# A change to a kernel

A Trainium2 kernel in raw Bass. Each change is traced through the code before it is run; then its result is given, and at the end why.

## The inputs

From the reference program:

~~~python
kernel_name = 'mk_adaln_d1_jaxref_r8_40161d'
_drawn_inputs = setup_inputs
def setup_inputs(seed: int=0):
    np.random.seed(seed)
    _w = jnp.asarray
    def _L0_attn_setup():
        import jax, jax.numpy as jnp
        import numpy as np
        B, L, E, H = (4, 128, 128, 16)
        D = E // H
        SPARSITY = 0.4
        NEG_INF = jnp.float32(-1e+30)
        key = jax.random.key(seed)
        ks = jax.random.split(key, 8)
        s = 0.02
        return {'hidden_states': jax.random.normal(ks[0], (B, L, E), jnp.float32), 'qkv_w': jax.random.normal(ks[1], (3 * E, E), jnp.float32) * s, 'qkv_b': jax.random.normal(ks[2], (3 * E,), jnp.float32) * s, 'r_w1': jax.random.normal(ks[3], (E // 4, E), jnp.float32) * s, 'r_b1': jax.random.normal(ks[4], (E // 4,), jnp.float32) * s, 'r_w2': jax.random.normal(ks[5], (H, E // 4), jnp.float32) * s, 'r_b2': jax.random.normal(ks[6], (H,), jnp.float32) * s}
    _L0_attn_in = _L0_attn_setup()
    def _L0_ffn_setup():
        import jax, jax.numpy as jnp
        import numpy as np
        B, T, D, E = (4, 128, 128, 8)
        HD = 4 * D
        key = jax.random.key(seed)
        k1, k2, k3, k4 = jax.random.split(key, 4)
        std = 0.5 * D ** (-0.5)
        bound = 3.0 ** 0.5 * std
        x = jax.random.normal(k1, (B, T, D), dtype=jnp.float32)
        router_w = jax.random.normal(k2, (E, D), dtype=jnp.float32) * 0.02
        expert_fc = jax.random.uniform(k3, (E, D, HD), dtype=jnp.float32, minval=-bound, maxval=bound)
        expert_proj = jax.random.normal(k4, (E, D, HD), dtype=jnp.float32) * 0.02
        return {'x': x, 'router_w': router_w, 'expert_fc': expert_fc, 'expert_proj': expert_proj}
    _L0_ffn_in = _L0_ffn_setup()
    _L0_c = _w((lambda *s: np.random.randn(*s).astype(np.float32) * 0.05)(1, 128))
    _L0_wmod = _w((lambda *s: np.random.randn(*s).astype(np.float32) * 0.05)(128, 6 * 128) * 128 ** (-0.5))
    _d = {'L0_attn_hidden_states': _L0_attn_in['hidden_states'], 'L0_attn_qkv_w': _L0_attn_in['qkv_w'], 'L0_attn_qkv_b': _L0_attn_in['qkv_b'], 'L0_attn_r_w1': _L0_attn_in['r_w1'], 'L0_attn_r_b1': _L0_attn_in['r_b1'], 'L0_attn_r_w2': _L0_attn_in['r_w2'], 'L0_attn_r_b2': _L0_attn_in['r_b2'], 'L0_ffn_router_w': _L0_ffn_in['router_w'], 'L0_ffn_expert_fc': _L0_ffn_in['expert_fc'], 'L0_ffn_expert_proj': _L0_ffn_in['expert_proj'], 'L0_c': _L0_c, 'L0_wmod': _L0_wmod}
    _x0 = _d['L0_attn_hidden_states']
    _d['L0_attn_hidden_states'] = jax.random.normal(jax.random.fold_in(jax.random.key(seed), 1), (1, 2048, 128), dtype=_x0.dtype)
    del _x0
    return _d
def setup_inputs(seed=0):
    import zlib
    import numpy as np
    out = dict(_drawn_inputs(seed))
    spreads = {}
    factors = {'L0_attn_qkv_w': 8.0,
     'L0_attn_qkv_b': 8.0,
     'L0_attn_r_w1': 8.0,
     'L0_attn_r_b1': 8.0,
     'L0_attn_r_w2': 8.0}
    for name, (base, spread) in spreads.items():
        noise = np.random.default_rng([zlib.crc32(name.encode()), seed]).standard_normal(out[name].shape)
        drawn = base * np.exp(spread * noise) if base else spread * noise
        out[name] = jnp.asarray(drawn.astype(out[name].dtype))
    for name, factor in factors.items():
        out[name] = (out[name] * factor).astype(out[name].dtype)
    return out
~~~

## The kernel

This version passes the check below. Parts that the changes do not touch are left out, as marked.

~~~python
import itertools
from contextlib import ExitStack
import concourse.bass as bass
from concourse import mybir
P = 128
F32 = mybir.dt.float32
BF16 = mybir.dt.bfloat16
FP16 = mybir.dt.float16
I32 = mybir.dt.int32
U32 = mybir.dt.uint32
ALU = mybir.AluOpType
ACT = mybir.ActivationFunctionType
AX = mybir.AxisListType
L = 2048
E = 128
H = 16
D = E // H
KEEP = int(L * 0.4)
NT = L // P
NP = H // 2
RH = E // 4
EPS = 1e-5
REM = KEEP - 6 * P
GAP = P - REM
BLOCKS = 7
SHARED = 3
STEPS = 13
EVEN_ORDER = [0, 1, 2, 4, 5, 6, 3]
ODD_ORDER = [3, 0, 1, 2, 4, 5, 6]
NOT_KEPT = 1023.0
PARTS = 3
KROWS = 6 * D
SROWS = KROWS + PARTS
SUNITS = 64
TURNED = [4, 5, 6, 0, 1, 2]
STEP_COLUMN = [TURNED.index(x) for x in EVEN_ORDER[:6]] + [6] + [7 + TURNED.index(x) for x in ODD_ORDER[1:]]
SCORE_COLS = [[(3 * P, 6 * P + REM), (0, 3 * P)], [(10 * P, 13 * P), (6 * P + GAP, 10 * P)]]
LEAD = 46
UNITS = list(range(SUNITS))
for after, kind in ((55, "turn_k"), (54, "turn_m_even"), (22, "turn_m_odd"), (16, "index"), (8, "turn_o")):
    UNITS.insert(after + 1, kind)
RING = 3
FIRST_UNITS = [kind for kind in UNITS if kind != "turn_o"]
FIRST_UNITS.insert(FIRST_UNITS.index(SUNITS - LEAD), "turn_second_k")
EARLY = 7
NE = 8
HD = 4 * E
SLOT_TILES = NT + NE
assert len(UNITS) % RING == 0
ROUNDS = 11
CHUNKS = 8
CT = L // CHUNKS
def constants():
    import numpy as np
    p = np.arange(P)
    cols = {}
    cols["ident"] = np.eye(P)
    cols["same_head"] = (p[:, None] % H == p[None, :] % H)
    cols["before"] = (p[:, None] % H == p[None, :] % H) & (p[:, None] // H < p[None, :] // H)
    cols["place"] = np.broadcast_to(p, (P, P))
    u, js = np.arange(NT) // CHUNKS, np.arange(NT) % CHUNKS
    cols["token"] = (CT * js + P * u)[None, :] + p[:, None]
    cols["blocks"] = np.broadcast_to(EVEN_ORDER + ODD_ORDER, (P, 2 * BLOCKS))
    add = np.zeros((P, NP, STEPS))
    for i in range(NP):
        add[:, i, :6] = 2 * i
        add[:, i, 7:] = 2 * i + 1
        add[:, i, 6] = np.where(p < REM, 2 * i, np.where(p >= GAP, 2 * i + 1, 1 << 20))
    cols["row_add"] = add.reshape(P, -1)
    lo = np.where(p % H % 2 == 0, SHARED * P + REM, SHARED * P)
    cols["gap_from"] = lo[:, None]
    holds = ((p < REM) | (p >= GAP))
    cols["holds"] = holds[:, None]
    cols["number"] = P * np.arange(NT)[None, :] + p[:, None]
    cols["lower"] = (p[:, None] < p[None, :])
    cols["expert"] = np.broadcast_to(np.repeat(np.arange(NE), NT) - NE, (P, NE * NT))
    cols["slot_tile"] = np.broadcast_to(np.repeat(np.arange(SLOT_TILES), NE), (P, SLOT_TILES * NE))
    st = np.zeros((ROUNDS + 1, 4))
    for r in range(ROUNDS):
        st[r] = np.arange(4) * (2.0 ** -4) * 4.0 ** -r
    cols["steps"] = np.broadcast_to(st.reshape(1, -1), (P, 4 * (ROUNDS + 1)))
# ... lines 82 to 87 left out
def has(i, step):
    return not isinstance(i, int) or 0 <= i + step < NP
def product(engine, factor, i):
    return factor * i if isinstance(i, int) else engine.snap(factor * i)
def build(nc, x, w_q, w_kv, b_q, b_kv, w_r1, b_r1, w_r2, b_r2, c_col, wmod, w_route, w_fc, w_proj, const, out):
    _, at = constants()
    NCONST = const.shape[1]
    q_parts_dram = nc.dram_tensor("q_parts_dram", (H, PARTS, D, L), BF16, kind="Internal").ap()
    kv_dram = nc.dram_tensor("kv_dram", (L * H, 2 * D), F32, kind="Internal").ap()
    slots_dram = nc.dram_tensor("slots_dram", (SLOT_TILES * P, E + 1), F32, kind="Internal").ap()
    with ExitStack() as ctx:
        def sb(name, shape, dt=F32):
            return ctx.enter_context(nc.sbuf_tensor(name, shape, dt))
        def ps(name, shape, dt=F32):
            return ctx.enter_context(nc.psum_tensor(name, shape, dt))
        def sem(name):
            return ctx.enter_context(nc.semaphore(name))
        X = sb("X", [P, NT, E])
        C = sb("C", [P, NCONST])
        WQ = sb("WQ", [P, E])
        WKV = sb("WKV", [P, 2 * E])
# ... lines 109 to 111 left out
        WMOD = sb("WMOD", [P, 6 * E])
        BQ = sb("BQ", [P, 1])
        BKV = sb("BKV", [P, 2 * E])
        BR1 = sb("BR1", [P, 1])
        BR2 = sb("BR2", [P, 1])
        ccol = sb("ccol", [P, 1])
        csig = sb("csig", [P, 1])
        silu = sb("silu", [P, 1])
        silu_b = sb("silu_b", [P, P])
        ones = sb("ones", [P, P])
        eps = sb("eps", [P, 1])
        warmed = sb("warmed", [P, 1])
        mod_col = sb("mod_col", [P, 6])
        one_ca = sb("one_ca", [P, 1])
# ... lines 126 to 129 left out
        XN = sb("XN", [P, NT, E])
        HT = sb("HT", [P, SLOT_TILES * P])
# ... lines 132 to 134 left out
        QBUF = sb("QBUF", [P, 3 * L + PARTS * L // 2])
        QF = QBUF[:, 0:L]
        QR = QBUF[:, L:3 * L].rearrange("p (a l) -> p a l", a=2)
        QP = QBUF[:, 3 * L:].bitcast(BF16).rearrange("p (a l) -> p a l", a=PARTS)
        WE = QBUF[:, 0:NE * 2 * HD].rearrange("p (n c) -> p n c", n=NE)
        KV = sb("KV", [P, NT, 2 * E])
# ... lines 141 to 151 left out
        need = sb("need", [P, 2])
        row_of = sb("row_of", [P, NT, H])
        block_of = sb("block_of", [P, NT, H])
        place16 = sb("place16", [P, P], FP16)
        ABUF = sb("ABUF", [P, 2 * L])
        rows_pool = sb("rows_pool", [P, NT])
        rows_act = sb("rows_act", [P, NT])
        pair_columns = sb("pair_columns", [P, 2, 2, NT * BLOCKS], FP16)
        apart = sb("apart", [P, NT, P], FP16)
        A1 = ABUF[:, :].bitcast(FP16).rearrange("p (b e t q) -> p b e t q", b=2, e=2, t=NT)
        B1 = sb("B1", [P, H, NT, BLOCKS], FP16)
        idx = sb("idx", [P, 2, STEPS], I32)
        G = sb("G", [P, 2, STEPS, 2 * D])
        KR = sb("KR", [P, 2, 2, STEPS, D])
        KS = sb("KS", [P, 2, STEPS, 64], BF16)
        RS = sb("RS", [P, 2, P], BF16)
        VS = sb("VS", [P, 2, STEPS, 32])
        KTM = sb("KTM", [P, 2, STEPS * P], BF16)
        KTE = sb("KTE", [P, 2, STEPS * P], BF16)
        QSM = sb("QSM", [P, 2, L], BF16)
        QSE = sb("QSE", [P, 2, L], BF16)
        identb = sb("identb", [P, P], BF16)
        tile_max = sb("tile_max", [P, 2, SUNITS])
        NM = sb("NM", [P, 3, 2 * NT])
        SM = sb("SM", [P, 2, PARTS, NT], BF16)
        MT = sb("MT", [PARTS * NT, 2, P], BF16)
        PR = sb("PR", [P, 2, L])
# ... lines 179 to 182 left out
        OS = sb("OS", [P, 512])
        REC = sb("REC", [P, 4, 4, 2])
        AT = sb("AT", [P, NT, E])
# ... lines 186 to 190 left out
        WROUTE = sb("WROUTE", [P, NE])
# ... lines 192 to 194 left out
        LM = sb("LM", [P, 4, NT])
        LE = KTM[:, 0, 0:2 * 6 * P].bitcast(F32).rearrange("p (a c) -> p a c", a=6)
        OH = sb("OH", [P, NE, NT])
        OHB = sb("OHB", [P, NE * NT], BF16)
        TOT = sb("TOT", [P, NE, NT])
        CUM = sb("CUM", [P, 1 + NE * NT])
        EN = sb("EN", [P, 6, NE])
        ENI = sb("ENI", [P, 2, NE], I32)
        SLB = sb("SLB", [P, NE, NT])
        SLC = sb("SLC", [P, NE, NT])
# ... lines 205 to 207 left out
        TE = KTM[:, 1, 0:2 * SLOT_TILES * NE].bitcast(F32).rearrange("p (s e) -> p s e", e=NE)
        TEF = sb("TEF", [P, SLOT_TILES])
        TEI = sb("TEI", [P, SLOT_TILES + 1], I32)
# ... lines 211 to 213 left out
        GAT = KV[:, :, 0:E]
        WB = QSM[:, :, :].bitcast(F32)
        RELU = QSE[:, :, :].bitcast(F32)
        RL, R2 = RELU[:, 0, :].rearrange("p (a c) -> p a c", a=2), RELU[:, 1, :].rearrange("p (a c) -> p a c", a=2)
        WFC, WPROJ = WB[:, :, 0:HD], WB[:, :, HD:]
        HS = KV[:, :, :].rearrange("p t c -> p (t c)")[:, 0:SLOT_TILES * (E + 1)].rearrange("p (t e) -> p t e", e=E + 1)
        H2T = AT[:, :, :].rearrange("p t e -> p (t e)")
        YS = PR[:, :, :].rearrange("p a c -> p (a c)")[:, 0:SLOT_TILES * P].rearrange("p (t e) -> p t e", e=E)
        ST = ps("ST", [P, 2, 1024])
        SC = ps("SC", [P, RING, 512])
        OP = ps("OP", [P, 512])
        MP, MI = SC[:, 1, :], SC[:, 2, :]
        def bank(pos):
            return SC[:, pos % RING, :]
        def bank16(pos):
            return SC[:, pos % RING, :].bitcast(BF16)
        def cc(name):
            a, b = at[name]
            return C[:, a:b]
        ident, same_head, before = cc("ident"), cc("same_head"), cc("before")
# ... lines 234 to 240 left out
        kv_biased = sem("kv_biased")
        warm = sem("warm")
        w_in = sem("w_in")
        wr2_zero = sem("wr2_zero")
# ... lines 245 to 281 left out
        onehot_odd = sem("onehot_odd")
        apart_ready = sem("apart_ready")
        paced = sem("paced")
        turning = sem("turning")
# ... lines 286 to 352 left out
        LEAD_UNITS = list(range(36)) + ["turn_m_even"] + list(range(36, LEAD))
# ... lines 354 to 371 left out
            def load_q(dst, i, par, loaded):
                for e in range(2):
                    src = q_parts_dram[bass.ds(2 * i + e, 1), :, :, :].rearrange("h a d l -> (h a d) l")
                    for row, n in ((0, 3), (3, 2), (5, 1)):
                        sp.dma_start(dst[64 * e + D * row:64 * e + D * (row + n), par, :],
                                     src[0:D * n, :]).then_inc(loaded, 16)
            def m_rows(i, par, e):
                sp.wait_ge([mt_even, mt_odd][e], i + 1)
                dst = QSE[64 * e + KROWS:64 * e + SROWS, par, :].rearrange("a (t q) -> a t q", q=P)
                sp.dma_start(dst, MT[:, e, :]).then_inc([mrow_even, mrow_odd][e], 16)
            def feed(i, b):
                if has(i, 1):
                    if has(i, -1):
                        sp.wait_ge(st_filled, 2 * STEPS * i)
                    load_q(QSE, i + 1, 1 - b, [qse_even, qse_odd][1 - b])
                m_rows(i, b, 1)
                if has(i, 2):
                    sp.wait_ge(s_filled, SUNITS * (i + 1))
                    load_q(QSM, i + 2, b, [qsm_even, qsm_odd][b])
                if has(i, 1):
                    m_rows(i + 1, 1 - b, 0)
# ... lines 393 to 412 left out
        def _(pool):
# ... lines 414 to 450 left out
            def add_bias(n):
                pool.wait_ge(kv_ready, n + 1)
                kv2 = KV[:, 2 * n:2 * n + 2, :]
                nc.gpsimd.tensor_tensor(kv2, kv2, BKV[:, :].rearrange("p (a c) -> p a c", a=1).to_broadcast([P, 2, 2 * E]),
                                        ALU.add).then_inc(kv_biased, 1)
# ... lines 456 to 465 left out
            def onehot(i, b):
                pool.wait_ge(idx_mm, i - 1)
                pool.wait_ge(prep_ready, i)
                pool.sem_inc(paced, 1)
                nc.gpsimd.tensor_copy(rows_pool[:, :], row_of[:, :, bass.ds(2 * i, 1)].rearrange("p t a -> p (t a)"))\
                    .then_inc(places_taken, 1)
                pool.wait_ge(places_taken, i - 2)
                pool.sem_inc(paced, 1)
                for t in range(NT):
                    last = nc.gpsimd.tensor_scalar(A1[:, b, 0, t, :], place16[:, :], rows_pool[:, t:t + 1], None, ALU.is_equal)
                last.then_inc(onehot_ready, 1)
            def gathers(i, b, steps=range(STEPS), fetched=gathered):
                pool.wait_ge(idx_ready, i + 1)
                if has(i, -1):
                    pool.wait_ge(v_ready, i)
                    pool.sem_inc(paced, 1)
                for s in steps:
                    pool.indirect_dma_start(
                        G[:, b, s, :], None, kv_dram,
                        bass.IndirectOffsetOnAxis(ap=idx[:, b, s:s + 1].bitcast(U32), axis=0),
                        bounds_check=L * H - 1, oob_is_err=False).then_inc(fetched, 16)
            def prep(i, b, s0=0, s1=STEPS):
                if s1 < STEPS:
                    pool.wait_ge(gathered_early, 16 * EARLY)
                else:
                    pool.wait_ge(gathered, 16 * (STEPS * (i + 1) - EARLY))
                pool.sem_inc(paced, 1)
                steps_done = 6 if s0 else 6 * i + 4 if has(i, -1) else 0
                k = G[:, b, s0:s1, 0:D]
                if has(i, -2):
                    pool.wait_ge(ktr_done, i - 1)
                    pool.sem_inc(paced, 1)
                def rep(ap, n):
                    return ap.rearrange("p s (a d) -> p s a d", a=1).to_broadcast([P, s1 - s0, n, D])
                def stack(c, n):
                    return KS[:, b, s0:s1, D * c:D * (c + n)].rearrange("p s (a d) -> p s a d", a=n)
# ... lines 502 to 523 left out
                nc.gpsimd.tensor_copy(RS[64:128, b, 64:128], KS[64:128, b, 6, :])\
                    .then_inc(prep_early if s1 < STEPS else prep_ready, 1)
            def prep_v(i, b):
                pool.wait_ge(prep_ready, i + 1)
# ... lines 528 to 550 left out
            def prepare(i, b):
                gathers(i, b)
                prep(i, b)
                if has(i, 1):
                    onehot(i + 1, 1 - b)
                prep_v(i, b)
            with pool.Fori(2, NP - 3, 2) as i:
                prepare(i, 0)
                prepare(i + 1, 1)
            for i in range(NP - 2, NP):
                prepare(i, i % 2)
            pool.wait_ge(gate_ready, 1)
            pool.wait_ge(o_norm, 2 * (NP - 1))
            for g in range(4):
                nc.gpsimd.tensor_tensor(GAT[:, 4 * g:4 * g + 4, 0:E - 2 * D], AT[:, 4 * g:4 * g + 4, 0:E - 2 * D],
                                        gate[:, 0:1, 0:E - 2 * D].to_broadcast([P, 4, E - 2 * D]), ALU.mult)\
                    .then_inc(gated, 1)
            pool.wait_ge(slot_ready, 1)
            pool.wait_ge(slots_zero, 16)
            for t in range(NT):
                pool.indirect_dma_start(
                    slots_dram, bass.IndirectOffsetOnAxis(ap=slot[:, t:t + 1].bitcast(U32), axis=0), XN2[:, t, :], None,
                    bounds_check=SLOT_TILES * P - 1, oob_is_err=False).then_inc(scattered, 16)
            pool.wait_ge(owner_ready, 1)
            pool.wait_ge(out_in, 16)
            for n in range(SLOT_TILES):
                pool.wait_ge(y_ready, n + 1)
                pool.indirect_dma_start(
                    out[0], bass.IndirectOffsetOnAxis(ap=owner[:, n:n + 1].bitcast(U32), axis=0), YS[:, n, :], None,
                    bounds_check=L - 1, oob_is_err=False, compute_op=ALU.add).then_inc(added, 16)
        @block.scalar
        def _(act):
            act.dma_start(ccol[:, :], c_col).then_inc(mod_in, 16)
            act.dma_start(WMOD[:, :], wmod).then_inc(mod_in, 16)
            act.wait_ge(mod_in, 32)
            nc.scalar.activation(csig[:, :], ccol[:, :], ACT.Sigmoid).then_inc(silu_ready, 1)
            for g in range(4):
                act.wait_ge(stats_ready, 8 * g + 8)
                nc.scalar.activation(std[:, 4 * g:4 * g + 4], mv[:, 4 * g:4 * g + 4, 1], ACT.Sqrt,
                                     bias=eps[:, 0:1]).then_inc(std_ready, 1)
            nc.scalar.activation(warmed[:, 0:1], ccol[:, :], ACT.Sigmoid).then_inc(warm, 1)
            act.wait_ge(wr2_zero, 3)
            act.dma_start(slots_dram.rearrange("(t p) e -> p t e", p=P),
                          zeros[:, :].rearrange("p (a e) -> p a e", a=1).to_broadcast([P, SLOT_TILES, E + 1]))\
               .then_inc(slots_zero, 16)
            act.wait_ge(mod_ready, 2)
            for g in range(4):
                act.wait_ge(xt_done, g + 1)
                nc.scalar.activation(HT[:, 512 * g:512 * g + 512], ST[:, g // 2, 512 * (g % 2):512 * (g % 2) + 512],
                                     ACT.Identity, bias=mod_col[:, 0:1], scale=one_ca[:, 0:1])\
                    .then_inc(ht_ready, 1)
            act.wait_ge(w_in, 16 * 9)
            act.wait_ge(h1_done, 1)
            nc.scalar.activation(H1[:, :], SC[:, 0, :], ACT.Relu, bias=BR1[:, 0:1]).then_inc(h1_ready, 1)
            act.wait_ge(logit_done, 1)
            nc.scalar.activation(logit_sigmoid[:, :], SC[:, 1, 0:CT], ACT.Sigmoid, bias=BR2[:, 0:1]).then_inc(score0, 1)
            act.wait_ge(score0, 1)
            nc.scalar.activation(raw_score[:, :], logit_sigmoid[:, :], ACT.Sigmoid).then_inc(score0, 1)
            for g in range(4):
                act.wait_ge(q_done, g + 1)
                src = ST[:, g // 2, 512 * (g % 2):512 * (g % 2) + 512]
                nc.scalar.activation(QF[:, 512 * g:512 * g + 512], src, ACT.Identity, bias=BQ[:, 0:1])\
                    .then_inc(q_ready, 1)
                nc.scalar.activation(QP[:, 0, 512 * g:512 * g + 512], src, ACT.Identity, bias=BQ[:, 0:1])\
                    .then_inc(q_ready, 1)
            act.wait_ge(warm, 1)
            nc.scalar.activation(warmed[:, 0:1], ccol[:, :], ACT.Exp).then_inc(warm, 1)
            for n in range(NT // 2):
                act.wait_ge(kv_done, n + 1)
                nc.scalar.activation(KV[:, 2 * n:2 * n + 2, :].rearrange("p t c -> p (t c)"),
                                     [OP[:, :], MI][n % 2], ACT.Copy).then_inc(kv_ready, 1)
                if n == 2:
                    act.wait_ge(qpart_p, 1)
                    nc.scalar.activation(QP[:, 1, :], QR[:, 0, :], ACT.Copy).then_inc(qpart_a, 1)
            act.wait_ge(qpart_p, 2)
            nc.scalar.activation(QP[:, 2, :], QR[:, 1, :], ACT.Copy).then_inc(qpart_a, 1)
            def copy_kt(i, b, pos):
                act.wait_ge(ktr_done, i + 1)
                turned = bank16(pos) if has(i, -1) else OP[:, :].bitcast(BF16)
                nc.scalar.activation(KTM[64:128, b, 6 * P:13 * P], turned[64:128, 0:7 * P], ACT.Copy)\
                    .then_inc(kt_odd, 1)
            def copy_o(i):
                act.wait_ge(pv_done, STEPS * (i + 1))
                if has(i, -1):
                    act.wait_ge(otr_done, i)
                nc.scalar.activation(OS[:, :], OP[:, :], ACT.Copy).then_inc(o_copied, 1)
            KT_STEP = UNITS.index("turn_k") * STEPS // len(UNITS)
            def take_columns(i, b):
                act.wait_ge(onehot_odd, i)
                act.wait_ge(idx_mm, i - 1)
                nc.scalar.activation(rows_act[:, :], row_of[:, :, bass.ds(2 * i + 1, 1)].rearrange("p t a -> p (t a)"), ACT.Copy)\
                    .then_inc(rA_ready, 1)
                nc.scalar.activation(pair_columns[:, b, :, :], B1[:, bass.ds(2 * i, 2), :, :].rearrange("p e t c -> p e (t c)"),
                                     ACT.Copy).then_inc(bp_ready, 1)
                act.wait_ge(rA_ready, i - 1)
            def distances(i, b, t):
                places = rows_act[:, t:t + 1] if has(i, -2) else row_of[:, t, 2 * i + 1:2 * i + 2]
                nc.scalar.activation(apart[:, t, :], place16[:, :], ACT.Abs, scale=-1.0, bias=places)\
                    .then_inc(apart_ready, 1)
            def onehot_of_distances(i, b):
                act.wait_ge(apart_ready, NT * (i + 1))
                if has(i, -2):
                    act.wait_ge(idx_mm, i - 1)
                nc.scalar.activation(A1[:, b, 1, :, :], apart[:, :, :], ACT.Relu, scale=-1.0, bias=ones[:, 0:1])\
                    .then_inc(onehot_odd, 1)
            act.wait_ge(pos_ready, 2)
            for i in range(2):
                if i:
                    act.wait_ge(onehot_odd, i)
                for t in range(NT):
                    distances(i, i, t)
                onehot_of_distances(i, i)
            act.wait_ge(onehot_ready, 4)
            take_columns(2, 0)
            for t in range(NT):
                distances(2, 0, t)
            onehot_of_distances(2, 0)
            copy_kt(0, 0, 2)
            def weights(i, b):
                steps_before, halves_before = product(act, STEPS, i), product(act, 2 * STEPS, i)
                for s in range(STEPS):
                    for half in range(2):
                        act.wait_ge(st_filled, halves_before + 2 * s + half + 1)
                        if has(i, -1) or s >= 2:
                            act.wait_ge(pv_done, steps_before + s - 1)
                        nc.scalar.activation(PR[:, (b + s) % 2, 1024 * half:1024 * half + 1024], ST[:, half, :], ACT.Exp,
                                             scale=float(D) ** -0.5).then_inc(exp_done, 1)
                        if half == 0 and s == KT_STEP and has(i, 2):
                            copy_kt(i + 2, b, UNITS.index("turn_k"))
                    second = FIRST_UNITS.index("turn_second_k")
                    if not has(i, -1) and s == second * STEPS // len(UNITS):
                        copy_kt(1, 1, second)
                    if s == 0 and has(i, -1):
                        copy_o(i - 1)
                    if has(i, 3):
                        if s == 0:
                            take_columns(i + 3, 1 - b)
                        if 1 <= s <= NT // 2:
                            distances(i + 3, 1 - b, 2 * s - 2)
                            distances(i + 3, 1 - b, 2 * s - 1)
                        if s == NT // 2 + 1:
                            onehot_of_distances(i + 3, 1 - b)
            weights(0, 0)
            with act.Fori(1, NP - 4, 2) as i:
                weights(i, 1)
                weights(i + 1, 0)
# ... lines 697 to 699 left out
            def turned2(g):
                act.wait_ge(xt2_done, g + 1)
                nc.scalar.activation(H2T[:, 512 * g:512 * g + 512], ST[:, g // 2, 512 * (g % 2):512 * (g % 2) + 512],
                                     ACT.Identity, bias=mod_col[:, 3:4], scale=one_cb[:, 0:1])\
                    .then_inc(h2_ready, 1)
            for g in range(4):
                act.wait_ge(stats2_ready, 8 * g + 8)
                nc.scalar.activation(std[:, 4 * g:4 * g + 4], mv[:, 4 * g:4 * g + 4, 1], ACT.Sqrt,
                                     bias=eps[:, 0:1]).then_inc(std2_ready, 1)
                if g:
                    turned2(g - 1)
# ... lines 711 to 713 left out
            for q in range((SLOT_TILES + 3) // 4):
                n = min(4, SLOT_TILES - 4 * q)
                act.wait_ge(hst_done, q + 1)
                nc.scalar.activation(HT[:, 512 * q:512 * q + P * n], ST[:, q % 2, 0:P * n],
                                     ACT.Identity, bias=mod_col[:, 3:4], scale=one_cb[:, 0:1])\
                    .then_inc(hst_ready, 1)
            def squared_relu(n, b):
                act.wait_ge(up_done, n + 1)
                if not isinstance(n, int) or n >= 2:
                    act.wait_ge(down_done, n - 1)
                nc.scalar.activation(RL[:, b, :], SC[:, b, :], ACT.Relu).then_inc(relu_done, 1)
                act.wait_ge(relu_done, n + 1)
                nc.scalar.activation(R2[:, b, :], RL[:, b, :], ACT.Square).then_inc(sq_done, 1)
# ... lines 727 to 732 left out
        def _(dve):
            v = nc.vector
            next_step = itertools.count(1).__next__
            v.memset(ones[:, :], 1.0).then_inc(dve_step, 1)
            dve.wait_ge(dve_step, next_step())
            v.memset(eps[:, :], EPS).then_inc(dve_step, 1)
            dve.wait_ge(dve_step, next_step())
            def statistics(g):
                dve.wait_ge(x_in[g], 16)
                for t in range(4 * g, 4 * g + 4):
                    v.bn_stats(stats[:, t, :], X[:, t, :]).then_inc(stats_ready, 1)
                for t in range(4 * g, 4 * g + 4):
                    dve.wait_ge(stats_ready, 8 * g + t - 4 * g + 1)
                    v.bn_aggr(mv[:, t, :], stats[:, t, :]).then_inc(stats_ready, 1)
            def normalize1(g):
                dve.wait_ge(std_ready, g + 1)
                v.reciprocal(rstd[:, 4 * g:4 * g + 4], std[:, 4 * g:4 * g + 4]).then_inc(dve_step, 1)
                dve.wait_ge(dve_step, next_step())
                for t in range(4 * g, 4 * g + 4):
                    v.tensor_scalar(XN[:, t, :], X[:, t, :], mv[:, t, 0:1], rstd[:, t:t + 1], ALU.subtract,
                                    ALU.mult).then_inc(xn_ready, 1)
            statistics(0)
            statistics(1)
            dve.wait_ge(silu_ready, 1)
            v.tensor_tensor(silu[:, :], ccol[:, :], csig[:, :], ALU.mult).then_inc(dve_step, 1)
            dve.wait_ge(dve_step, next_step())
            v.tensor_scalar(silu_b[:, :], ones[:, :], silu[:, 0:1], None, ALU.mult).then_inc(silu_ready, 1)
            normalize1(0)
            statistics(2)
# ... lines 762 to 766 left out
            dve.wait_ge(mod_ready, 1)
            v.tensor_scalar(one_ca[:, :], mod_col[:, 1:2], 1.0, None, ALU.add).then_inc(mod_ready, 1)
            normalize1(3)
            v.tensor_scalar(one_cb[:, :], mod_col[:, 4:5], 1.0, None, ALU.add).then_inc(dve_step, 1)
            dve.wait_ge(dve_step, next_step())
            g_ps = OP[:, P:3 * P]
# ... lines 773 to 792 left out
            dve.wait_ge(dve_step, next_step())
            v.tensor_copy(place16[:, :], cc("place")).then_inc(dve_step, 1)
            dve.wait_ge(dve_step, next_step())
            v.tensor_copy(identb[:, :], ident).then_inc(init_dve, 1)
            dve.wait_ge(score0, 2)
            v.tensor_scalar(scores_r[:, :], raw_score[:, :], 0.5, None, ALU.max).then_inc(dve_step, 1)
            dve.wait_ge(dve_step, next_step())
            v.tensor_scalar(candidate[:, 0, :], steps[:, 0:4], 0.5, None, ALU.add).then_inc(dve_step, 1)
            dve.wait_ge(dve_step, next_step())
            for r in range(ROUNDS):
                for k in range(3):
                    v.tensor_scalar(count_scratch[:, k, :], scores_r[:, :], candidate[:, r, k + 1:k + 2], None, ALU.is_ge, ALU.add,
                                    accum_out=counts[:, r, k:k + 1]).then_inc(search_dve, 1)
                if r + 1 <= ROUNDS:
                    v.tensor_scalar(next_from[:, r, :], steps[:, 4 * (r + 1):4 * (r + 2)], candidate[:, r, 0:1], None,
                                    ALU.add).then_inc(dve_step, 1)
                    dve.wait_ge(dve_step, next_step())
                dve.wait_ge(search_pe, r + 1)
                v.tensor_scalar(reach_scratch[:, r, :], SC[:, r % 2, 0:3], KEEP - 0.5, None, ALU.is_ge, ALU.add,
                                accum_out=reached[:, r:r + 1]).then_inc(dve_step, 1)
                dve.wait_ge(dve_step, next_step())
# ... lines 814 to 816 left out
            T = candidate[:, ROUNDS, 0:1]
            v.tensor_scalar(above[:, :], scores_r[:, :], T, None, ALU.is_gt, ALU.add, accum_out=totals[:, 0:1])\
                .then_inc(sel_pe, 1)
            v.tensor_scalar(ties[:, :], scores_r[:, :], T, None, ALU.is_equal, ALU.add, accum_out=totals[:, 1:2])\
                .then_inc(sel_pe, 1)
            dve.wait_ge(sel_pe, 2)
            v.tensor_tensor_scan(SG[:, :], ones[:, 0:1].to_broadcast([P, CT]), above[:, :], 0.0, ALU.mult, ALU.add)\
                .then_inc(dve_step, 1)
            dve.wait_ge(dve_step, next_step())
            v.tensor_tensor_scan(SE[:, :], ones[:, 0:1].to_broadcast([P, CT]), ties[:, :], 0.0, ALU.mult, ALU.add)\
                .then_inc(dve_step, 1)
            dve.wait_ge(dve_step, next_step())
# ... lines 829 to 850 left out
            dve.wait_ge(dve_step, next_step())
            v.tensor_scalar(W5[:, :], W1[:, :], NOT_KEPT, None, ALU.add).then_inc(pos_ready, 1)
            dve.wait_ge(pos_done, 2)
            v.tensor_copy(place_int[:, :], MP[:, 0:CT]).then_inc(dve_step, 1)
# ... lines 855 to 858 left out
            dve.wait_ge(dve_step, next_step())
            v.tensor_copy(row_of[:, :, :].rearrange("p t h -> p (t h)"), row_int[:, :]).then_inc(pos_ready, 1)
            v.tensor_copy(block_of[:, :, :].rearrange("p t h -> p (t h)"), block_int[:, :]).then_inc(pos_ready, 1)
            def index(i, b, pos):
                dve.wait_ge(idx_mm, i + 1)
                if has(i, -2):
                    dve.wait_ge(gathered, 16 * (STEPS * (i - 1) - EARLY))
                v.scalar_tensor_tensor(idx[:, b, :], bank(pos)[:, 0:STEPS], float(H),
                                       row_add[:, bass.ds(STEPS * i, STEPS)],
                                       ALU.mult, ALU.add).then_inc(idx_ready, 1)
            def maximum(b, u, pos, units_before):
                e, half = u // 32, u % 2
                a, z = SCORE_COLS[e][half]
                dve.wait_ge(s_filled, units_before + u + 1)
                v.tensor_reduce(tile_max[:, b, u:u + 1], bank(pos)[:, 0:z - a], AX.X, ALU.max)\
                    .then_inc(s_reduced, 1)
# ... lines 875 to 886 left out
                        .then_inc(m_chain, 1)
                    dve.wait_ge(m_chain, k + 2 * part + 3)
                v.tensor_copy(SM[:, e, 2, :], NM[:, 2, 0:NT]).then_inc([m_split_even, m_split_odd][e], 1)
            def copy_mt(i, e, pos):
                dve.wait_ge([mtr_even, mtr_odd][e], i + 1)
                if has(i, -1):
                    dve.wait_ge([mrow_even, mrow_odd][e], 16 * i)
                v.tensor_copy(MT[:, e, :], bank16(pos)[0:PARTS * NT, 0:P]).then_inc([mt_even, mt_odd][e], 1)
            def copy_kt(i, b, pos):
                if has(i, -1):
                    dve.wait_ge(ktr_done, i + 1)
                else:
                    dve.wait_ge(ktr_early, 1)
                v.tensor_copy(KTM[0:64, b, 0:7 * P], bank16(pos)[0:64, 0:7 * P]).then_inc(kt_even, 1)
            def copy_kte(i, b):
                dve.wait_ge(kt_odd, i + 1)
                dve.wait_ge(kt_even, i + 1)
                if has(i, -2):
                    dve.wait_ge(st_filled, 2 * STEPS * (i - 1))
                v.tensor_copy(KTE[:, b, :], KTM[:, b, :]).then_inc(kte_ready, 1)
            def normalize(i, pos):
                dve.wait_ge(otr_done, i + 1)
                t = bank(pos).rearrange("p (b g c) -> p b g c", b=4, g=4)
                if has(i, -1):
                    dve.wait_ge(o_norm, 2 * i)
                v.reciprocal(REC[:, :, :, :], t[:, :, :, D::16]).then_inc(rec_ready, 1)
                dve.wait_ge(rec_ready, i + 1)
                for e in range(2):
                    dst = AT[:, :, bass.ds(2 * D * i + D * e, D)].rearrange("p (g b) d -> p b g d", g=4)
                    v.tensor_tensor(dst, t[:, :, :, 16 * e:16 * e + D],
                                    REC[:, :, :, e:e + 1].to_broadcast([P, 4, 4, D]), ALU.mult)\
                        .then_inc(o_norm, 1)
            def onehot(i, b):
                for t in range(NT):
                    last = v.tensor_scalar(A1[:, b, 0, t, :], place16[:, :], row_of[:, t, 2 * i:2 * i + 1], None,
                                           ALU.is_equal)
                last.then_inc(onehot_ready, 1)
            def columns(h0, h1):
                for h in range(h0, h1):
                    e = h % 2
                    v.tensor_tensor(B0[:, h, :, :], block_of[:, :, h:h + 1].to_broadcast([P, NT, BLOCKS]),
                                    blocks[:, BLOCKS * e:BLOCKS * (e + 1)].rearrange("p (a n) -> p a n", a=1)
                                    .to_broadcast([P, NT, BLOCKS]), ALU.is_equal).then_inc(b_parts, 1)
                dve.wait_ge(b_parts, h1)
                last = v.tensor_tensor(B1[:, h0:h1, :, :], B0[:, h0:h1, :, :],
                                       token.rearrange("p (a t b) -> p a t b", a=1, b=1)
                                       .to_broadcast([P, h1 - h0, NT, BLOCKS]), ALU.mult)
                last.then_inc(onehot_ready, 1)
            dve.wait_ge(pos_ready, 3)
            columns(0, 2)
            onehot(0, 0)
            index(0, 0, 0)
            onehot(1, 1)
            columns(2, H)
            index(1, 1, 1)
            dve.wait_ge(idx_mm, 1)
            onehot(2, 0)
            copy_kt(0, 0, 2)
            for n, kind in enumerate(LEAD_UNITS):
                if kind == "turn_m_even":
                    copy_mt(0, 0, n)
                else:
                    if kind == 32:
                        split_max(0, 0, 0)
                    if kind == 40:
                        copy_kte(0, 0)
                    maximum(0, kind, n, 0)
            def pair(i, b):
                units = product(dve, SUNITS, i)
                last_pair = not has(i, 1)
                for pos, kind in enumerate(UNITS if has(i, -1) else FIRST_UNITS):
                    if kind == "turn_o":
                        normalize(i - 1, pos)
# ... lines 960 to 971 left out
                    elif kind == "turn_k":
                        if has(i, 2):
                            copy_kt(i + 2, b, pos)
                    else:
                        u = LEAD + kind
                        if u < SUNITS:
                            maximum(b, u, pos, units)
# ... lines 979 to 996 left out
            def statistics2(g):
                for t in range(4 * g, 4 * g + 4):
                    v.bn_stats(stats[:, t, :], X2[:, t, :]).then_inc(stats2_ready, 1)
                for t in range(4 * g, 4 * g + 4):
                    dve.wait_ge(stats2_ready, 8 * g + t - 4 * g + 1)
                    v.bn_aggr(mv[:, t, :], stats[:, t, :]).then_inc(stats2_ready, 1)
            def normalize2(g):
                dve.wait_ge(std2_ready, g + 1)
                v.reciprocal(rstd[:, 4 * g:4 * g + 4], std[:, 4 * g:4 * g + 4]).then_inc(tail_step, 1)
                dve.wait_ge(tail_step, next_tail())
                for t in range(4 * g, 4 * g + 4):
                    v.tensor_scalar(XN2[:, t, 0:E], X2[:, t, :], mv[:, t, 0:1], rstd[:, t:t + 1], ALU.subtract,
                                    ALU.mult).then_inc(xn2_ready, 1)
# ... lines 1010 to 1024 left out
            def te(ap):
                return ap.rearrange("p (t e) -> p t e", e=NE)
            def bc(ap):
                return ap.rearrange("p (t a) -> p t a", a=1).to_broadcast([P, NT, NE])
            LG = OP[:, 0:NT * NE]
# ... lines 1030 to 1040 left out
            dve.wait_ge(tail_step, next_tail())
            v.tensor_tensor(te(LE[:, 3, :]), te(LE[:, 2, :]), bc(LM[:, 3, :]), ALU.is_equal).then_inc(tail_step, 1)
            dve.wait_ge(tail_step, next_tail())
            expert = cc("expert").rearrange("p (e t) -> p t e", e=NE)
# ... lines 1045 to 1047 left out
            dve.wait_ge(tail_step, next_tail())
            v.tensor_tensor(OH[:, :, :].rearrange("p e t -> p t e"), expert, bc(slotF[:, :]), ALU.is_equal)\
                .then_inc(tail_step, 1)
            dve.wait_ge(tail_step, next_tail())
            v.tensor_copy(OHB[:, :], OH[:, :, :].rearrange("p e t -> p (e t)")).then_inc(oh_ready, 1)
            dve.wait_ge(rank_done, 1)
            RANK = OP[:, 0:P]
            v.tensor_copy(TOT[:, :, :].rearrange("p e t -> p (e t)"), OP[:, P:2 * P]).then_inc(tail_step, 1)
            dve.wait_ge(tail_step, next_tail())
            v.tensor_tensor_scan(CUM[:, 1:], ones[:, 0:NE * NT], TOT[:, :, :].rearrange("p e t -> p (e t)"), 0.0,
                                 ALU.mult, ALU.add).then_inc(tail_step, 1)
            dve.wait_ge(tail_step, next_tail())
# ... lines 1060 to 1062 left out
            dve.wait_ge(tail_step, next_tail())
            v.tensor_scalar(EN[:, 1, :], EN[:, 0, :], P - 1.0, None, ALU.add).then_inc(tail_step, 1)
            dve.wait_ge(tail_step, next_tail())
            v.tensor_copy(ENI[:, 0, :], EN[:, 1, :]).then_inc(tail_step, 1)
# ... lines 1067 to 1070 left out
            dve.wait_ge(tail_step, next_tail())
            v.tensor_tensor_scan(EN[:, 3, :], ones[:, 0:NE], EN[:, 2, :], 0.0, ALU.mult, ALU.add)\
                .then_inc(tail_step, 1)
            dve.wait_ge(tail_step, next_tail())
# ... lines 1075 to 1096 left out
            dve.wait_ge(tail_step, next_tail())
            v.tensor_scalar(TEI[:, 0:SLOT_TILES], TEF[:, :], NE - 1.0, None, ALU.min).then_inc(tile_ready, 1)
            dve.wait_ge(tile_ready, 1)
            dve.wait_ge(we_in, 32)
# ... lines 1101 to 1103 left out
            def load_expert(n, b):
                dve.reg_load(expert_reg[b], TEI[0:1, bass.ds(n, 1)])
            def take_fc(n, b, e):
                if not isinstance(n, int):
                    dve.wait_ge(up_done, n - 1)
                v.tensor_copy(WFC[:, b, :], WE[:, bass.ds(e, 1), 0:HD].rearrange("p a c -> p (a c)"))\
                    .then_inc(fc_ready, 1)
            def take_proj(n, b, e):
                if not isinstance(n, int):
                    dve.wait_ge(down_done, n - 1)
                v.tensor_copy(WPROJ[:, b, :], WE[:, bass.ds(e, 1), HD:].rearrange("p a c -> p (a c)"))\
                    .then_inc(proj_ready, 1)
            def gated_result(n, b):
                dve.wait_ge(down_done, n + 1)
                v.tensor_tensor(YS[:, bass.ds(n, 1), :].rearrange("p a e -> p (a e)"), ST[:, b, 0:E], gate[:, 1, :],
                                ALU.mult).then_inc(y_ready, 1)
# ... lines 1120 to 1135 left out
        def _(pe):
# ... lines 1137 to 1160 left out
            def q_chunk(g):
                mm(ST[:, g // 2, 512 * (g % 2):512 * (g % 2) + 512], WQ[:, :], HT[:, 512 * g:512 * g + 512],
                   start=True, stop=True).then_inc(q_done, 1)
            def kv(n):
                if n >= 2:
                    pe.wait_ge(kv_ready, n - 1)
                to = [OP[:, :], MI][n % 2]
                for t in range(2):
                    last = mm(to[:, 2 * E * t:2 * E * t + 2 * E], HT[:, P * (2 * n + t):P * (2 * n + t) + P], WKV[:, :],
                              start=True, stop=True)
                last.then_inc(kv_done, 1)
            pe.wait_ge(score0, 2)
            for r in range(ROUNDS):
                pe.wait_ge(search_dve, 3 * (r + 1))
                mm(SC[:, r % 2, 0:3], same_head16[:, :], counts[:, r, :], start=True, stop=True).then_inc(search_pe, 1)
                if r < 4:
                    q_chunk(r)
                else:
                    kv(r - 4)
            pe.wait_ge(sel_pe, 2)
# ... lines 1181 to 1187 left out
            def index_mm(i, b, pos):
                pe.wait_ge(onehot_ready, i + 3 if has(i, -1) else 2)
                pe.wait_ge(onehot_odd, i + 1)
                if has(i, -2):
                    pe.wait_ge(bp_ready, i - 1)
                for e in range(2):
                    for t in range(NT):
                        cols = pair_columns[:, b, e, BLOCKS * t:BLOCKS * (t + 1)] if has(i, -2) else B1[:, 2 * i + e, t, :]
                        last = mm(bank(pos)[:, 6 * e:6 * e + BLOCKS], A1[:, b, e, t, :], cols,
                                  start=(e == 0 and t == 0), stop=(e == 1 and t == NT - 1), skip_group_check=True)
                last.then_inc(idx_mm, 1)
            def turn_k(i, b, pos):
                pe.wait_ge(prep_ready, i + 1)
                pe.sem_inc(turning, 1)
                for s in range(STEPS):
                    col = STEP_COLUMN[s]
                    if s <= 6:
                        o = bank16(pos)[0:64, P * col:P * col + P]
                        last = nc.tensor.transpose(o, RS[:, b, 0:64] if s == 6 else KS[:, b, s, :], identb[:, :])
                    if s >= 6:
                        o = bank16(pos)[64:128, P * (col - 6):P * (col - 6) + P]
                        last = nc.tensor.transpose(o, RS[:, b, 64:128] if s == 6 else KS[:, b, s, :], identb[:, :])
                last.then_inc(ktr_done, 1)
            def turn_m(i, e, pos):
                pe.wait_ge([m_split_even, m_split_odd][e], i + 1)
                pe.sem_inc(turning, 1)
                nc.tensor.transpose(bank16(pos)[0:PARTS * NT, 0:P], SM[:, e, :, :].rearrange("p a t -> p (a t)"),
                                    identb[:, :]).then_inc([mtr_even, mtr_odd][e], 1)
            def turn_o(i, pos):
                pe.wait_ge(o_copied, i + 1)
                for q in range(4):
                    last = nc.tensor.transpose(bank(pos)[:, P * q:P * q + P], OS[:, P * q:P * q + P], ident)
                last.then_inc(otr_done, 1)
            def score_tile(i, b, u, pos, rows=P):
                e, qt, half = u // 32, u % 32 // 2, u % 2
                a, z = SCORE_COLS[e][half]
                mm(bank(pos)[:, 0:z - a], QSM[0:rows, b, P * qt:P * qt + P], KTM[0:rows, b, a:z],
                   start=True, stop=True).then_inc(s_filled, 1)
            def free_bank(i, pos, units):
                while True:
                    pos -= RING
                    if pos < 0:
                        i, pos, units = i - 1, pos + len(UNITS), units - SUNITS
                    kind = (UNITS if has(i, -1) else FIRST_UNITS)[pos]
                    if isinstance(i, int) and i < 0:
                        pe.wait_ge(s_reduced, LEAD - len(UNITS) + pos + 1)
                    elif done(i, kind):
                        continue
# ... lines 1236 to 1247 left out
                    elif kind == "turn_m_even":
                        pe.wait_ge(mt_even, i + 2)
                    else:
                        pe.wait_ge(s_reduced, units + LEAD + kind + 1)
                    return
            def scores(i, b, s, c, halves_before):
                half = c // 2
                n = halves_before + 2 * s + half
                if (has(i, -1) or s >= 1) and c % 2 == 0:
                    pe.wait_ge(exp_done, n - 1)
                col = STEP_COLUMN[s]
                rows = 64 + KROWS if s < 6 else P
                last = mm(ST[:, half, 512 * (c % 2):512 * (c % 2) + 512], KTE[0:rows, b, P * col:P * col + P],
                          QSE[0:rows, b, 512 * c:512 * c + 512], start=True, stop=True)
                if c % 2:
                    last.then_inc(st_filled, 1)
# ... lines 1264 to 1278 left out
            def done(i, kind):
                if kind in ("index", "turn_k"):
                    return not has(i, 2)
                if kind in ("turn_m_odd", "turn_o", "turn_second_k"):
                    return False
                return not has(i, 1) and (kind == "turn_m_even" or LEAD + kind >= SUNITS)
            def unit(i, b, pos, units):
                kind = (UNITS if has(i, -1) else FIRST_UNITS)[pos]
                last_pair = not has(i, 1)
                if done(i, kind):
# ... lines 1289 to 1302 left out
                elif kind == "turn_m_even":
                    if not last_pair:
                        turn_m(i + 1, 0, pos)
                else:
                    u = LEAD + kind
                    if u < SUNITS:
                        score_tile(i, b, u, pos)
# ... lines 1310 to 1321 left out
            for s in range(EARLY):
                o = bank16(2)[0:64, P * STEP_COLUMN[s]:P * STEP_COLUMN[s] + P]
                last = nc.tensor.transpose(o, RS[:, 0, 0:64] if s == 6 else KS[:, 0, s, :], identb[:, :])
            last.then_inc(ktr_early, 1)
            pe.wait_ge(kt_even, 1)
            pe.wait_ge(idx_ready, 2)
            pe.wait_ge(qsm_even, 16 * 6)
            for n, kind in enumerate(LEAD_UNITS):
                if n >= RING:
                    before_it = LEAD_UNITS[n - RING]
                    if before_it == "turn_m_even":
                        pe.wait_ge(mt_even, 1)
                    else:
                        pe.wait_ge(s_reduced, before_it + 1)
                if kind == "turn_m_even":
                    turn_m(0, 0, n)
                elif kind < 32:
                    if kind == 28:
                        pe.wait_ge(prep_ready, 1)
                        for s in range(EARLY - 1, STEPS):
                            col = STEP_COLUMN[s] - 6
                            o = OP[:, :].bitcast(BF16)[64:128, P * col:P * col + P]
                            last = nc.tensor.transpose(o, RS[:, 0, 64:128] if s == 6 else KS[:, 0, s, :], identb[:, :])
                        last.then_inc(ktr_done, 1)
                    score_tile(0, 0, kind, n, rows=64)
                else:
                    if kind == 32:
                        pe.wait_ge(kt_odd, 1)
                    score_tile(0, 0, kind, n)
            pe.wait_ge(s_reduced, LEAD)
            def pair(i, b):
                units, halves_before = product(pe, SUNITS, i), product(pe, 2 * STEPS, i)
# ... lines 1354 to 1385 left out
            def route(g):
                pe.wait_ge(h2_ready, g + 1)
                for t in range(4 * g, 4 * g + 4):
                    last = mm(OP[:, NE * t:NE * t + NE], H2T[:, P * t:P * t + P], WROUTE[:, :], start=True, stop=True)
                last.then_inc(route_done, 1)
# ... lines 1391 to 1411 left out
            def up(n, b):
                pe.wait_ge(fc_ready, n + 1)
                if not isinstance(n, int) or n >= 2:
                    pe.wait_ge(relu_done, n - 1)
                for c in range(4):
                    last = mm(SC[:, b, P * c:P * c + P], WFC[:, b, P * c:P * c + P], HT[:, bass.ds(n * P, P)],
                              start=True, stop=True)
                last.then_inc(up_done, 1)
            def down(n, b):
                pe.wait_ge(proj_ready, n + 1)
                pe.wait_ge(sq_done, n + 1)
                if not isinstance(n, int) or n >= 2:
                    pe.wait_ge(y_ready, n - 1)
                for c in range(4):
                    last = mm(ST[:, b, 0:E], R2[:, b, P * c:P * c + P], WPROJ[:, b, P * c:P * c + P],
                              start=(c == 0), stop=(c == 3))
                last.then_inc(down_done, 1)
# ... lines 1429 to 1438 left out
def kernel(**inputs):
# ... lines 1440 to 1446 left out
    arrays = {
# ... lines 1448 to 1451 left out
        "b_kv": np.tile(b[1:].transpose(1, 0, 2).reshape(1, 2 * E), (P, 1)),
        "w_r1": g["L0_attn_r_w1"].T,
        "b_r1": np.tile(g["L0_attn_r_b1"], 4).reshape(P, 1),
        "w_r2": np.tile(g["L0_attn_r_w2"].T, (4, 1)),
        "b_r2": np.tile(g["L0_attn_r_b2"], CHUNKS).reshape(P, 1),
# ... lines 1457 to 1466 left out
    args = [nc.dram_tensor(k, a.shape, mybir.dt.from_np(a.dtype), kind="ExternalInput").ap() for k, a in arrays.items()]
    args.append(nc.dram_tensor("out_0", (1, L, E), F32, kind="ExternalOutput").ap())
# ... lines 1469 to 1472 left out
~~~

## The check

Each version is built for the chip and then run in the instruction-level simulator with its race detector on. The run must end, and the outputs must be finite and agree with the reference within bounds. A version can fail by a data race, a semaphore race, a deadlock, NaN or inf, wrong values, a read of memory that it has not written, or a refusal by the build. The simulator fills memory that was never written with NaN and refuses most reads of bytes that still belong to an earlier tile. The race detector takes semaphore waits and drains, with what follows from them, as order. Queue order serves between TensorE's matmuls and transposes, except in the row-tile case below; on another engine it does not order a compute instruction's write after an earlier compute instruction's read, whatever the distance. It also counts as data races, when nothing orders them, two engines on one PSUM bank and 32-partition quadrant, reads included; two matmuls from different row tiles of one tiling mode into one bank and quadrant; and two Pool instructions in which different Q7 cores both read or both write the same 16 partitions, the cores being counted from each operand's start partition. A wait on an engine's compute instruction covers its earlier compute instructions. Most reads of SBUF or PSUM bytes last written under another tensor's name are refused, padding included.

## Change 1, to the kernel above

~~~diff
--- before.py
+++ after.py
@@ -35,7 +35,7 @@
 TURNED = [4, 5, 6, 0, 1, 2]
 STEP_COLUMN = [TURNED.index(x) for x in EVEN_ORDER[:6]] + [6] + [7 + TURNED.index(x) for x in ODD_ORDER[1:]]
 SCORE_COLS = [[(3 * P, 6 * P + REM), (0, 3 * P)], [(10 * P, 13 * P), (6 * P + GAP, 10 * P)]]
-LEAD = 46
+LEAD = 48
 UNITS = list(range(SUNITS))
 for after, kind in ((55, "turn_k"), (54, "turn_m_even"), (22, "turn_m_odd"), (16, "index"), (8, "turn_o")):
     UNITS.insert(after + 1, kind)
~~~

### Trace

1. The diff has one hunk: `LEAD` goes from 46 to 48. It alters `LEAD_UNITS` (PE and DVE lead loops), the place of "turn_second_k" in `FIRST_UNITS`, the split `u = LEAD + kind` in `pair`, `done`, `free_bank`, and `second`, from which the ACT step is derived. It touches the SC banks, `QSM`, `KTM`, `tile_max`, and the semaphores s_filled, s_reduced, kt_odd, kt_even and st_filled. No shape grows.

2. Lead loops. `LEAD_UNITS` is 0..35, turn_m_even, 36..47: 49 entries, formerly 47. Entry n uses bank n % 3 on both engines. At n=48 (kind 47), PE waits for s_reduced >= 46, set by the reducer of n=45. DVE waits for s_filled >= 48 and reads bank 0. `SCORE_COLS[1][1]` is 10P-(6P+77) = 435 columns, within a bank.

3. Does the pair's first unit overwrite bank 0, which n=48 also used? `pe.wait_ge(s_reduced, LEAD)` is now 48, so every lead bank is drained. The i<0 branch of `free_bank` gives 48-69+66+1=46 for the first reuse, already met.

4. Units of a pair. Kinds 0..15 give u=48..63, and kinds 16..63 give the next pair's 0..47. Each pair still receives 64 score tiles: 48 early, 16 late. In `free_bank`, units+LEAD+kind+1 follows the same numbering. In the last pair `done` drops kinds from 16 on.

5. The m rows. Even maxima 0..31 of the next pair now end at kind 47, before turn_m_even after kind 54. Odd maxima end at kind 15, before turn_m_odd after kind 22. Both producers moved earlier. The middle of `split_max` and its call in `pair` are left out.

6. QSM reuse: `sp.wait_ge(s_filled, SUNITS * (i + 1))` still counts all 64 tiles of pair i before loading i+2 into the same half. Two more tiles of i+1 do not let it pass early, since the last tiles of i precede them on PE. That is closed.

7. First pair. `FIRST_UNITS` lacks turn_o, and turn_second_k goes before kind 16. Positions are now 0..15, turn_second_k at 16, kind 16 at 17, index at 18, kind 17 at 19. Formerly they were index 17, kind 17 at 18, turn_second_k at 19, kind 18 at 20. The length is 69 both times.

8. ACT side: second*13//69 is 16*13//69 = 3, and was 19*13//69 = 3. `copy_kt(1, 1, second)` stands after the half loop of s=3. ACT must therefore pass st_filled >= 2*3+1+1 = 8 before it raises kt_odd to 2. The bank is 16 % 3 = 1, in agreement with DVE and PE.

9. Who needs kt_odd = 2? Position 17 is tile 0 of pair 1 and reads all 128 rows of KTM[:,1] over 3P..6P+51, with columns 6P.. of rows 64:128 coming from that ACT copy. Position 19 reuses bank 1, which ACT is still to read. Their exact waits lie in omitted parts of `unit` and `free_bank`, but correct data and bank order require the ACT copy first.

10. Has PE by then issued step 3's scores? `scores(i, b, s, c, halves_before)` is written for one quarter c, and st_filled rises at c=1 and c=3. Count 8 needs s=3, c=3, quarter 15 of 52. The interleave in `pair` is left out. If the 69 units are spread over 52 quarters, position 20 falls at 20*52/69 = 15.07, just at quarter 15, which fits the old placement. Position 17 falls at 12.8 and position 19 at 14.3, both before quarter 15.

11. Under that spread PE waits at position 17 or 19 for kt_odd 2, ACT waits in s=3 half 1 for st_filled 8, and the raising matmul is behind PE's wait. This is a cycle. For comparison, turn_k at position 60 falls at quarter 45.2, and ACT copies it after half 0 of s=11, exactly where quarter 45 fills that half; the placement suggests quarter-level interleave. If units instead follow all four quarters of a step, position 17 comes after quarter 15 and nothing hangs.

12. Could PE skip such a wait and race instead? The old order needed the same RAW protection on KTM, and moving the constant removes no wait. A race is less likely than a stall.

13. Weighing: banks, counts and maxima stay consistent. The fault met first would be the stall in pair 0 between PE's wait on the second pair's turned K and ACT's copy after step 3. It rests on an interleave not printed, though the placements of both copies point to it. The forecast is deadlock, with a pass as the alternative.

Verdict before the run: it deadlocks (chance of passing: 42 in 100).

### Result

The version deadlocked.

~~~text
DeadlockException: Deadlock detected!
simulate(): machine quiescent with 6 timeline(s) still parked — deadlock:
  Core 0: PE waits for ACT, ACT waits for PE.
  The program has branches, so an instruction said to be still to come may never run.
  Core 0: PE is stuck at I-4514 (EventSemaphore, just before kernel.py:1224): kt_odd (Sem160) is 1 and must be >= 2. ACT I-1267 (Activation, kernel.py:630) would add 1, but comes 2 instructions after I-1264, where ACT is stuck; 4 more instructions would add to it.
  Core 0: ACT is stuck at I-1264 (EventSemaphore, just before kernel.py:676): st_filled (Sem178) is 7 and must be >= 8. PE I-4554 (Matmult, kernel.py:1260) would add 1, but comes 37 instructions after I-4514, where PE is stuck; 148 more instructions would add to it.
  Core 0: DVE is stuck at I-2579 (TensorReduce, kernel.py:873): s_filled (Sem167) is 64 and must be >= 65. PE I-4515 (Matmult, kernel.py:1224) would add 1, but comes 1 instruction after I-4514, where PE is stuck; 319 more instructions would add to it.
  Core 0: SP is stuck at I-103 (DMACopy, kernel.py:381): mt_odd (Sem175) is 0 and must be >= 1. DVE I-2596 (TensorCopy, kernel.py:894) would add 1, but comes 9 instructions after I-2579, where DVE is stuck; 5 more instructions would add to it.
  Core 0: PL is stuck at I-497 (EventSemaphore, just before kernel.py:483): idx_ready (Sem141) is 2 and must be >= 3. DVE I-2582 (TensorScalarPtr, kernel.py:866) would add 1, but comes 2 instructions after I-2579, where DVE is stuck; 3 more instructions would add to it.
~~~

## Trying a fix

Steps 8 and 11 found this fault. PE I-4514 wants `kt_odd` 2; ACT I-1264 wants `st_filled` 8 before `copy_kt(1, 1, second)`, with 7 reached. That copy must follow half 0 of step 3, whose count 7 is already reached.

~~~diff
--- before.py
+++ after.py
@@ -678,7 +678,7 @@
                         if half == 0 and s == KT_STEP and has(i, 2):
                             copy_kt(i + 2, b, UNITS.index("turn_k"))
-                    second = FIRST_UNITS.index("turn_second_k")
-                    if not has(i, -1) and s == second * STEPS // len(UNITS):
-                        copy_kt(1, 1, second)
+                        second = FIRST_UNITS.index("turn_second_k")
+                        if half == 0 and not has(i, -1) and s == second * STEPS // len(UNITS):
+                            copy_kt(1, 1, second)
                     if s == 0 and has(i, -1):
                         copy_o(i - 1)
~~~

After half 0 of step 3 ACT waits only for `ktr_done` 2, which PE raises at position 16, before its stuck wait. The copy then gives `kt_odd` 2, and PE can fill the next half. The count of copies and their order stay the same. The risk is a second fault in omitted parts of `pair`, hidden so far, such as the maxima split or a bank wait tuned to 46. The printed counts follow `LEAD`, so a pass is likely. Chance of passing: 84 in 100.

The patched version passed the check.

The run confirms that with the copy after half 0 the cycle is gone and no second fault shows in the check; the patched version was not run on a chip. It cures the fault and keeps `LEAD = 48`, adding no wait. It gives up having the second `Exp` of step 3 ahead of the copy: in pair 0 that activation now queues behind the wait for `ktr_done`.

## Why change 1 failed

Each engine runs its waits in program order, so a wait must not stand before work that its own release needs. This comes from the code and the message. With `LEAD = 46` tile 0 of pair 1 stood at position 20, likely after the second half's matmul (the interleave in `pair` is left out).

A chip would hang too, since the Trainium skill's "Debugging Trainium Hangs" lists unsatisfiable semaphore waits as a cause (not run).

The trace in hindsight. The forecast was right, by the true cause: steps 8 to 11 decided it.

Step 2 is false in the count of "s_reduced >= 46". `LEAD_UNITS[45]` is kind 44, so the wait is `before_it + 1` = 45.

Step 10 rested on a guess at the left-out interleave. The result fits it in that position 17 comes before quarter 15, not in the exact place: PE stopped at position 17 with the first half of step 3 filled and the second not. It also settles "position 17 or 19" as 17 and excludes units placed after all four quarters of a step. Step 12's race was not reached, and the patched version shows none.

To carry over. When a constant shifts units in one engine's interleaved schedule, check at the finest grain whether every consumer still comes after the work that the other engine needs before its matching copy. A rounded step such as 16*13//69 can stay at 3 while the order breaks.
